# A change to a kernel

A Trainium2 kernel in raw Bass. Each change is traced through the code before it is run; then its result is given, and at the end why.

## The inputs

From the reference program:

~~~python
kernel_name = 'mk_adj_preln_d2_adj_r2_4ad4a1'
~~~

The reference program's inputs, by name, type and shape:

~~~text
x: float32 [16, 512, 384]
adj: float32 [16, 512, 512]
L0_gnn_Wl: float32 [2, 384, 384]
L0_gnn_bl: float32 [2, 384]
L0_gnn_Ws: float32 [2, 384, 384]
L0_gnn_bs: float32 [2, 384]
L0_gnn_Wr: float32 [2, 384, 384]
L0_gnn_br: float32 [2, 384]
L0_gnn_ln_w: float32 [2, 384]
L0_gnn_ln_b: float32 [2, 384]
L1_gnn_W_left: float32 [2, 384, 384]
L1_gnn_W_right: float32 [2, 384, 384]
L1_gnn_W_lin: float32 [2, 384, 384]
L1_gnn_b_lin: float32 [2, 384]
L1_gnn_ln_a: float32 [2, 384]
L1_gnn_ln_b: float32 [2, 384]
~~~

## The kernel

This version passes the check below. Parts that the changes do not touch are left out, as marked.

~~~python
from contextlib import ExitStack
import concourse.bass as bass
from concourse import mybir
ALU = mybir.AluOpType
ACT = mybir.ActivationFunctionType
AX_X = mybir.AxisListType.X
F32 = mybir.dt.float32
F32R = mybir.dt.float32r
P = 128
LAYERS = 4
SOFT, EXPL, BOTH = (0, 1), (2, 3), (0, 1, 2, 3)
PLAIN, MAXED = (0,), (1,)
NORM_EPS, ATT_EPS, SOFT_EPS, EXP_EPS = 1e-5, 1e-10, 1e-12, 1e-3
# ... lines 14 to 19 left out
        nxt, none_next = (l + 1) % LAYERS, last and l == LAYERS - 1
# ... lines 21 to 36 left out
    it, earlier = it if isinstance(it, tuple) else (it, 0)
    return (it, earlier + int(turns))
class Signal:
    def __init__(self, ctx, nc, name, keys, step=1, ahead=0, lead=0):
        self.sem = ctx.enter_context(nc.semaphore(name))
        self.index = {k: n for n, k in enumerate(keys)}
        assert len(self.index) == len(keys)
        self.turn, self.step, self.ahead, self.lead = len(keys), step, ahead, lead
# ... lines 45 to 47 left out
    def at(self, it, key, back=0):
        it, earlier = it if isinstance(it, tuple) else (it, 0)
        return (it + 1) * (self.turn * self.step) + (self.index[key] + 1 - back + (self.lead - earlier) * self.turn) * self.step
def program(nc, x, adj, adj_t, wl, bl, ws, bs, wr, br, ln_w, ln_b, w_left, w_right, w_lin, b_lin, ln_a, ln_b2, norm_t, out):
    G, S, D = x.shape
    NT, NC, PAIRS = S // P, D // P, G // 2
    DX = D + 2
    SCALE = float(D) ** -0.5
# ... lines 56 to 59 left out
    def keys(section, layers, n, loop=LOOP):
        return [(b, l, i) for s, b, l in loop if s == section and l in layers for i in range(n)]
    def jobs_of(s, b, l):
        soft = l in SOFT
# ... lines 64 to 96 left out
        held, before = {}, {}
# ... lines 98 to 102 left out
    ROW_KEYS = [(b, l, t) for s, b, l in LOOP if l in SOFT and s in "EF" for t in ([0] if s == "E" else range(1, NT))]
    MAX_KEYS = [(b, l, t) for b, l, t in ROW_KEYS if l in MAXED]
    V_KEYS = [(b, l, i) for k, b, l, i in jobs if k == "V"]
    with ExitStack() as ctx:
        def sb(name, shape, dt=F32):
            return ctx.enter_context(nc.sbuf_tensor(name, shape, dt))
        def signal(name, k, step=1, ahead=0, lead=0):
            return Signal(ctx, nc, name, k, step, ahead, lead)
        bank = [ctx.enter_context(nc.psum_tensor(f"bank{i}", [P, 512], F32)) for i in range(8)]
        xin = [sb(f"xin{b}", [P, NT, D]) for b in range(2)]
        xs = [sb(f"x{b}", [P, NT, D]) for b in range(2)]
        adjs = [sb(f"adj{b}", [P, NT, S]) for b in range(2)]
        adjt = [sb(f"adjT{b}", [P, NT, S]) for b in range(2)]
# ... lines 116 to 119 left out
        htf = sb("hTf", [P, HRING, S])
        e = sb("e", [P, NT, S])
        upper = sb("upper", [P, NT, P])
        lower = sb("lower", [P, NT, P])
        athi = sb("attThi", [P, NT + 1, S], F32R)
        atlo = sb("attTlo", [P, NT + 1, S], F32R)
        vhi = sb("vhi", [P, 2 * NT, DX], F32R)
        vlo = sb("vlo", [P, 2 * NT, DX], F32R)
        mhi = vhi[:, :, :].rearrange("p a b -> p (a b)")[:, 0:2 * NC * S].rearrange("p (m s) -> p m s", s=S)
        mlo = vlo[:, :, :].rearrange("p a b -> p (a b)")[:, 0:2 * NC * S].rearrange("p (m s) -> p m s", s=S)
# ... lines 130 to 137 stand in the diff
        bias = sb("bias", [P, 3, D])
        gb = sb("gb", [P, 2, D])
        gbt = sb("gbT", [P, 2, 2, NC])
        ident = sb("ident", [P, P])
        m_up = sb("m_up", [P, P])
        m_lo = sb("m_lo", [P, P])
        half = sb("half", [P, 2, NT])
        stats = sb("stats", [P, NT, 6])
        xstats = sb("xstats", [P, NT, 6])
        carrier = sb("carrier", [P, 1])
# ... lines 148 to 154 stand in the diff
        adj_in = [signal(f"adj_in{b}", ["a"], 16, 1) for b in range(2)]
        adjt_in = [signal(f"adjT_in{b}", ["a"], 16, 1) for b in range(2)]
        w_in = [signal(f"w_in{s}", [1, 2, 3, 0], 16, 1) for s in range(3)]
        bias_in = [signal(f"bias_in{s}", [1, 2, 3, 0] if s == 2 else [1, 0], 16, 1) for s in range(3)]
# ... lines 159 to 161 left out
        full = {k: signal("full_" + k, ROW_KEYS if k == "U" else [(b, l, i) for kk, b, l, i in jobs if kk == k], 1,
                          {"T": NC, "U": 1}.get(k, 0))
                for k in ("T", "U", "M", "V", "HS", "D", "C", "UA", "UB")}
# ... lines 165 to 168 left out
        relu_done = signal("relu_done", keys("T", BOTH, NC), 1, NC)
        hthi_done = signal("hThi_done", keys("T", BOTH, NC), 1, NC)
        htlo_done = signal("hTlo_done", keys("T", BOTH, NC), 1, NC)
        max_done = signal("max_done", MAX_KEYS)
        nmax_done = signal("nmax_done", MAX_KEYS)
        above_done = signal("above_done", keys("E", SOFT, 2), 1, 2)
        exp_done = signal("exp_done", keys("F", BOTH, NT))
        masked_done = signal("masked_done", keys("F", SOFT, NT))
        diag_done = signal("diag_done", keys("F", SOFT, NT))
# ... lines 178 to 188 stand in the diff
        dhi_done = signal("dhi_done", keys("D", SOFT, NT + 1))
        dlo_done = signal("dlo_done", keys("D", SOFT, NT + 1))
        mhi_done = signal("mhi_done", keys("E", EXPL, 2 * NC), lead=1)
        mlo_done = signal("mlo_done", keys("E", EXPL, 2 * NC))
        adjr_done = signal("adjR_done", keys("E", (2,), 1))
        adjl_done = signal("adjL_done", keys("E", EXPL, 1))
        adjl2_done = signal("adjL2_done", keys("E", EXPL, 1))
        right_done = signal("right_done", keys("F", EXPL, NT))
        left_done = signal("left_done", keys("F", EXPL, NT))
        scores_done = signal("scores_done", keys("F", EXPL, NT))
        weighted_done = signal("weighted_done", keys("F", EXPL, NT))
# ... lines 200 to 215 stand in the diff
        affine_done = signal("affine_done", keys("R", BOTH, NT), lead=3)
        resid_done = signal("resid_done", keys("R", BOTH, NT))
        x_keys = [(b, 0 if s == "X" else 1, t) for s, b, l in LOOP if s in "XN" for t in range(NT)]
# ... lines 219 to 222 left out
        xva_done = signal("xva_done", x_one, 1, 2)
        xroot_done = signal("xroot_done", x_one, 1, 2)
        xoff_done = signal("xoff_done", x_one, 1, 2)
# ... lines 226 to 232 stand in the diff
        def e_turn(it, b, l):
            return ago(it, (b, l) == (0, 0))
        def turns(eng, run, own, split_w=None):
            for s in own:
                s.credit(eng)
            for s in AHEAD:
                run(*s, -1, None)
            if split_w:
                for s in range(3):
                    split_w(s, 0, -1)
            for s in LOOP:
                run(*s, 0, False)
            with eng.Fori(1, PAIRS - 1) as it:
                for s in LOOP:
                    run(*s, it, False)
            for s in LAST:
                run(*s, PAIRS - 1, True)
# ... lines 250 to 263 left out
        def _(sp):
# ... lines 265 to 270 left out
            def load_x(b, pair, h):
                rows = x[pair * 2 + b].rearrange("(t p) d -> p t d", p=P)
# ... lines 273 to 291 left out
            def run(s, b, l, it, last):
                nxt = (l + 1) % LAYERS
                if s == "F" and b == 0 and l in (0, 2):
                    prev = ago(it, l == 0)
                    sp.wait_ge(affine_done.sem, affine_done.at(prev, (1, 3 if l == 0 else 1, NT - 1)))
                    g_, b_ = (ln_w, ln_b) if l == 0 else (ln_a, ln_b2)
                    sp.dma_start(gb[:, 0, :], g_[1:2, :].partition_broadcast(P)).then_inc(gb_in.sem, 16)
                    sp.dma_start(gb[:, 1, :], b_[1:2, :].partition_broadcast(P)).then_inc(gb_in.sem, 16)
                if s == "F" and b == 0:
                    for w in range(3):
# ... lines 302 to 314 stand in the diff
                        sp.wait_ge(resid_done.sem, resid_done.at(it, (b, l, tiles.stop - 1)))
                        load_x(b, it + 1, h)
                if s == "R" and l == LAYERS - 1:
                    rows = out[it * 2 + b].rearrange("(t p) d -> p t d", p=P)
                    for h, tiles in enumerate(HALVES):
                        sp.wait_ge(resid_done.sem, resid_done.at(it, (b, l, tiles.stop - 1)))
                        sp.dma_start(rows[:, tiles, :], xs[b][:, tiles, :]).then_inc(stored[b].sem, 16)
# ... lines 322 to 326 left out
            with sp.Fori(1, PAIRS - 1) as it:
                for s in LOOP:
                    run(*s, it, False)
            for s in LAST:
                run(*s, PAIRS - 1, True)
            for b in range(2):
                sp.wait_ge(stored[b].sem, stored[b].at(PAIRS - 1, "o"))
        @block.tensor
        def _(pe):
            before = {False: occupants(LOOP), True: occupants(LAST)}
            def open_bank(job, it, last):
                if last is not None:
# ... lines 339 to 345 stand in the diff
            def split_product(dst, terms, ready=None):
                total = 3 * len(terms)
                k = 0
                for n, (shi, slo, rhi, rlo) in enumerate(terms):
                    if ready:
                        ready(n)
                    for a, c in ((shi, rhi), (shi, rlo), (slo, rhi)):
                        ins = pe.matmul(dst, a, c, start=(k == 0), stop=(k == total - 1))
                        k += 1
                return ins
            def wait_h(b, l, it):
                pe.wait_ge(hthi_done.sem, hthi_done.at(it, (b, l, NC - 1)))
# ... lines 358 to 361 left out
            def rows_times_w(job, b, t, s, it, last):
                dst = open_bank(job, it, last)
                cols = slice(t * P, (t + 1) * P)
                split_product(dst[:, 0:D], [(hthi[b][:, c, cols], htlo[b][:, c, cols], whi[:, s, c, :], wlo[:, s, c, :])
                                            for c in range(NC)]).then_inc(full[job[0]].sem, 1)
            def complete_scores(b, l, it):
                pe.wait_ge(above_done.sem, above_done.at(e_turn(it, b, l), (b, l, 1)))
                for t in range(1, NT):
                    dst = bank[bank_of[("U", b, l, t)]]
                    for j in range(min(t, NT - 2)):
                        ins = pe.transpose(dst[:, j * P:(j + 1) * P], (upper, lower)[j][:, t - 1 - j, :], ident[:, :])
                    ins.then_inc(full["U"].sem, 1)
            def run(s, b, l, it, last):
                soft = l in SOFT
                for job in jobs_of(s, b, l):
# ... lines 377 to 385 left out
                        ins.then_inc(full["T"].sem, 1)
# ... lines 387 to 395 left out
                            ins.then_inc(full["U"].sem, 1)
# ... lines 397 to 407 left out
                                                  for c in range(NC)]).then_inc(full["M"].sem, 1)
# ... lines 409 to 419 left out
                    if kind in ("UA", "UB"):
# ... lines 421 to 423 left out
                        cols = slice(i * P, (i + 1) * P)
                        dst = open_bank(job, it, last)
# ... lines 426 to 428 left out
                    if kind == "D":
# ... lines 430 to 434 left out
                        dst = open_bank(job, it, last)
                        for t in range(NT):
                            src = lower[:, t, :] if i == DIAG else upper[:, t, :] if t == i else e[:, t, i * P:(i + 1) * P]
                            ins = pe.transpose(dst[:, t * P:(t + 1) * P], src, ident[:, :])
                        ins.then_inc(full["D"].sem, 1)
                    if kind == "C" and soft:
                        cols = slice(i * P, (i + 1) * P)
                        dst = open_bank(job, it, last)
                        pairs = [(j, j) for j in range(i, NT)] + [(DIAG, NT + i)] + [(j, NT + j) for j in range(i)]
                        def parts_ready(k):
                            a = pairs[k][0]
                            pe.wait_ge(dhi_done.sem, dhi_done.at(it, (b, l, a)))
                            pe.wait_ge(dlo_done.sem, dlo_done.at(it, (b, l, a)))
# ... lines 448 to 457 stand in the diff
                        dst = open_bank(job, it, last)
                        def rows_ready(j):
                            pe.wait_ge(ahi_done.sem, ahi_done.at(it, (b, l, j)))
                            pe.wait_ge(alo_done.sem, alo_done.at(it, (b, l, j)))
                            pe.wait_ge(vhi_done.sem, vhi_done.at(it, (b, l, j)))
                            pe.wait_ge(vlo_done.sem, vlo_done.at(it, (b, l, j)))
                        split_product(dst[:, 0:DX], [(athi[:, j, cols], atlo[:, j, cols], linhi[:, j, :], linlo[:, j, :])
                                                     for j in range(NT)], rows_ready if i == 0 else None).then_inc(full["C"].sem, 1)
            pe.wait_ge(masks_done, 3)
            pe.wait_ge(const_done, 3)
            turns(pe, run, [*full.values(), row1_done])
        def source_of(kind, b, l, i):
            return bank[bank_of[(kind, b, l, i)]]
        @block.scalar
        def _(act):
            def split_w(s, l, it):
                act.wait_ge(w_in[s].sem, w_in[s].at(it, l))
# ... lines 475 to 482 stand in the diff
                    if last is not None and b == 1:
                        act.wait_ge(relu_done.sem, relu_done.at(ago(it, 1), (0, 0, NC - 1)))
                    if last is not None:
                        act.wait_ge(gain_done.sem, gain_done.at(ago(it, b), (b, LAYERS - 1, NT - 1)))
                src = xin[b] if ph == 0 else xs[b]
                for t in range(NT):
                    act.activation(n[:, t, :], src[:, t, :], ACT.Identity, bias=xvec["off"][:, b, ph, t:t + 1],
                                   scale=xvec["root"][:, b, ph, t:t + 1]).then_inc(xnorm_done.sem, 1)
            def normalise(b, l, it):
                act.wait_ge(off_done.sem, off_done.at(it, (b, l, 0)))
                for t in range(NT):
                    act.activation(n[:, t, :], n[:, t, :], ACT.Identity, bias=vecs["off"][:, b, l, t:t + 1],
                                   scale=vecs["rs"][:, b, l, t:t + 1]).then_inc(norm_done.sem, 1)
            def softmax_exp(b, l, t, it):
                act.wait_ge(nmax_done.sem, nmax_done.at(e_turn(it, b, l) if t == 0 else it, (b, l, t)))
                act.activation(e[:, t, :], source_of("U", b, l, t)[:, :], ACT.Exp, bias=vecs["nmax"][:, b, l, t:t + 1],
                               scale=SCALE, accum_out=vecs["esum"][:, b, l, t:t + 1]).then_inc(exp_done.sem, 1)
            def plain_exp(b, l, t, it):
                act.wait_ge(full["U"].sem, full["U"].at(e_turn(it, b, l) if t == 0 else it, (b, l, t)))
                act.activation(e[:, t, :], source_of("U", b, l, t)[:, :], ACT.Exp, scale=SCALE,
                               accum_out=vecs["esum"][:, b, l, t:t + 1]).then_inc(exp_done.sem, 1)
# ... lines 504 to 514 left out
            def run(s, b, l, it, last):
# ... lines 516 to 523 left out
                        act.wait_ge(full["T"].sem, full["T"].at(it, (b, l, c)))
# ... lines 525 to 531 left out
                            act.activation(htf[:, relu_done.index[(b, l, c)] % HRING, :], source_of("T", b, l, c)[:, :], ACT.Relu).then_inc(relu_done.sem, 1)
                if s == "E" and not soft:
                    for i in range(2 * NC):
                        act.wait_ge(full["M"].sem, full["M"].at(it, (b, l, i)))
                        act.activation(mhi[:, i, :], source_of("M", b, l, i)[:, :], ACT.Copy).then_inc(mhi_done.sem, 1)
# ... lines 537 to 540 left out
                    act.wait_ge(full["U"].sem, full["U"].at(it, (b, l, 0)))
# ... lines 542 to 570 left out
                if s == "D" and l in MAXED:
                    for i in range(NT + 1):
                        act.wait_ge(full["D"].sem, full["D"].at(it, (b, l, i)))
                        act.activation(athi[:, i, :], source_of("D", b, l, i)[:, :], ACT.Copy).then_inc(dhi_done.sem, 1)
                if s == "K":
                    if b == 1:
                        k, i = ("HS", NT - 1) if soft else ("V", NT - 1)
# ... lines 578 to 605 stand in the diff
            def weigh(b, l, t, it):
                dve.wait_ge(exp_done.sem, exp_done.at(it, (b, l, t)))
                dve.tensor_tensor(e[:, t, :], e[:, t, :], adjt[b][:, t, :], ALU.mult).then_inc(weighted_done.sem, 1)
# ... lines 609 to 621 left out
                dve.tensor_scalar(xvec["va"][:, b, ph, :], xmv[:, b, ph, :, 1], NORM_EPS, None, ALU.add).then_inc(xva_done.sem, 1)
            def row_max(b, l, t, it):
                dve.wait_ge(full["U"].sem, full["U"].at(it, (b, l, t)))
                dve.tensor_reduce(vecs["rmax"][:, b, l, t:t + 1], source_of("U", b, l, t)[:, :], AX_X, ALU.max).then_inc(max_done.sem, 1)
                dve.wait_ge(max_done.sem, max_done.at(it, (b, l, t)))
                dve.tensor_scalar(vecs["nmax"][:, b, l, t:t + 1], vecs["rmax"][:, b, l, t:t + 1], -SCALE, None,
                                  ALU.mult).then_inc(nmax_done.sem, 1)
# ... lines 629 to 633 left out
                                         vecs["diag"][:, b, l, t:t + 1]).then_inc(diag_done.sem, 1)
# ... lines 635 to 641 left out
                dve.scalar_tensor_tensor(out=xvec["off"][:, b, ph, :], in0=xmv[:, b, ph, :, 0], scalar=-1.0,
                                         in1=xvec["root"][:, b, ph, :], op0=ALU.mult, op1=ALU.mult).then_inc(xoff_done.sem, 1)
# ... lines 644 to 654 left out
            def run(s, b, l, it, last):
# ... lines 656 to 673 left out
                        dve.tensor_tensor(mlo[:, i, :], source_of("M", b, l, i)[:, :], mhi[:, i, :].bitcast(F32),
                                          ALU.subtract).then_inc(mlo_done.sem, 1)
# ... lines 676 to 681 left out
                if s == "F" and soft:
                    if l in PLAIN:
# ... lines 684 to 689 left out
                    if (b, l) == (0, 0) and not in_first(it):
                        offset_x(1, 0, x_turn(it, 1, 0))
# ... lines 692 to 708 stand in the diff
                            for tile in {NT: (0, 1), NT + 1: (2, 3)}.get(i, ()):
                                stats_x(*beside, tile, x_turn(it, *beside))
                            if i == NT + 2:
                                aggregate_x(*beside, x_turn(it, *beside))
                        if l in PLAIN and 1 <= i <= NT:
                            diagonal_parts(b, l, i - 1, it)
                        if l in PLAIN and i > NT:
                            plain_att_lo(b, l, i - NT - 1, it)
                        if l in MAXED and i >= NT:
                            diagonal_parts(b, l, i - NT, it)
# ... lines 719 to 725 stand in the diff
                    for t in range(NT):
                        lo = t * P
                        dve.wait_ge(full["UA"].sem, full["UA"].at(it, (b, l, t)))
                        if t == 0:
                            dve.wait_ge(ahi_done.sem, ahi_done.at(it, (b, l, 0), 1))
                        ua, ub = (source_of(k, b, l, t) for k in ("UA", "UB"))
                        if t == 0:
                            dve.tensor_tensor(e[:, t, 0:P], ua[:, P:2 * P], adjs[b][:, t, 0:P], ALU.mult)
                            dve.tensor_tensor(lower[:, t, :], ua[:, 0:P], upper[:, t, :], ALU.mult).then_inc(left_done.sem, 1)
                            dve.wait_ge(full["UB"].sem, full["UB"].at(it, (b, l, t)))
                            dve.tensor_tensor(e[:, t, P:S], ub[:, 0:S - P], adjs[b][:, t, P:S], ALU.mult).then_inc(right_done.sem, 1)
                        elif t < NT - 1:
# ... lines 738 to 740 left out
                            off = group_width("UB", t) - (S - lo)
# ... lines 742 to 758 left out
                if s == "H" and l in PLAIN:
                    plain_att_lo(b, l, NT - 1, it)
                    plain_att_lo(b, l, DIAG, it)
                if s == "H" and soft:
                    dve.wait_ge(bias_in[2].sem, bias_in[2].at(w_turn(it, l), l))
# ... lines 764 to 785 stand in the diff
                        dve.tensor_tensor(atlo[:, i, :], source_of("D", b, l, i)[:, :], athi[:, i, :].bitcast(F32),
                                          ALU.subtract).then_inc(dlo_done.sem, 1)
                if s == "K":
                    if soft:
# ... lines 790 to 810 stand in the diff
                    dve.wait_ge(stats_done.sem, stats_done.at(it, (b, l, NT - 1)))
                    dve.tensor_copy(carrier[:, :], stats[:, NT - 1, 0:1])
                    for t in range(NT):
# ... lines 814 to 839 stand in the diff
                    if b == 1 and none_left(l, last):
                        aggregate_x(1, 0, it)
                if s == "R" and last and (b, l) == (1, LAYERS - 1):
# ... lines 843 to 848 left out
            dve.memset(half[:, 0, :], 0.5).then_inc(const_done, 1)
            dve.memset(half[:, 1, :], -0.5).then_inc(const_done, 1)
# ... lines 851 to 858 stand in the diff
        def _(pool):
# ... lines 860 to 870 stand in the diff
                                   ALU.pow).then_inc(xroot_done.sem, 1)
            def affine(b, l, it):
                pool.wait_ge(gb_in.sem, gb_in.at(it, l))
                for t in range(NT):
                    pool.wait_ge(gain_done.sem, gain_done.at(it, (b, l, t)))
                    pool.tensor_tensor(hs[:, t, :], hs[:, t, :], gb[:, 1, :], ALU.add).then_inc(affine_done.sem, 1)
# ... lines 877 to 879 left out
            def run(s, b, l, it, last):
                soft = l in SOFT
# ... lines 882 to 885 left out
                if s == "T":
                    for c in range(NC):
                        pool.wait_ge(hthi_done.sem, hthi_done.at(it, (b, l, c)))
                        pool.tensor_tensor(htlo[b][:, c, :], htf[:, relu_done.index[(b, l, c)] % HRING, :], hthi[b][:, c, :].bitcast(F32),
                                           ALU.subtract).then_inc(htlo_done.sem, 1)
                if s == "F" and soft:
# ... lines 892 to 898 stand in the diff
                            pool.wait_ge(lower_done.sem, lower_done.at(it, (b, l, t)))
                            pool.tensor_tensor(blk, blk, m_lo[:, :], ALU.mult).then_inc(upper_done.sem, 1)
                        if l in MAXED and i < NT:
                            pool.wait_ge(masked_done.sem, masked_done.at(it, (b, l, i)))
                            pool.tensor_tensor(upper[:, i, :], diagonal(e)[i], m_up[:, :], ALU.mult).then_inc(upper_done.sem, 1)
                if s == "E" and not soft:
                    if l == 2:
                        pool.wait_ge(masked_done.sem, masked_done.at(it, (b, 1, NT - 1)))
                        for blk in diagonal(adjs[b]):
                            ins = pool.tensor_tensor(blk, blk, m_up[:, :], ALU.mult)
                        ins.then_inc(adjr_done.sem, 1)
# ... lines 910 to 912 left out
                        pool.wait_ge(full["D"].sem, full["D"].at(it, (1, 1, NT)))
                    for t, blk in enumerate(diagonal(adjt[b])):
                        ins = pool.tensor_tensor(upper[:, t, :], blk, m_up[:, :], ALU.mult)
                    ins.then_inc(adjl_done.sem, 1)
                    pool.wait_ge(adjl_done.sem, adjl_done.at(it, (b, l, 0)))
                    for t, blk in enumerate(diagonal(adjt[b])):
                        ins = pool.tensor_tensor(upper[:, t, :], blk, upper[:, t, :], ALU.subtract)
                    ins.then_inc(adjl2_done.sem, 1)
                if s == "F" and not soft:
                    for t in range(NT):
                        if t == 2 and beside:
                            root_x(*beside, it)
# ... lines 925 to 942 stand in the diff
                    if b == 1:
                        split_w(2, (l + 1) % LAYERS, it)
                if s == "R" and last and (b, l) == (1, LAYERS - 1):
# ... lines 946 to 951 left out
            for m, op, sign in ((ident, ALU.is_equal, 1), (m_up, ALU.is_gt, 1), (m_lo, ALU.is_gt, -1)):
                pool.affine_select(out=m[:, :], in_=m[:, :], compare_op=op, fill=0.0, base=0,
# ... lines 954 to 960 stand in the diff
def kernel(**inputs):
    import numpy as _np
    import concourse.bacc as _bacc
# ... lines 964 to 985 left out
~~~

## The check

Each version is built for the chip and then run in the instruction-level simulator with its race detector on. The run must end, and the outputs must be finite and agree with the reference within bounds. A version can fail by a data race, a semaphore race, a deadlock, NaN or inf, wrong values, a read of memory that it has not written, or a refusal by the build. The simulator fills memory that was never written with NaN and refuses most reads of bytes that still belong to an earlier tile.

## Change 1, to the kernel above

~~~diff
--- before.py
+++ after.py
@@ -130,8 +130,7 @@
         linhi = sb("linhi", [P, NT, DX], F32R)
         linlo = sb("linlo", [P, NT, DX], F32R)
         hs = sb("hs", [P, NT, D])
-        RING = 4
-        biased = sb("biased", [P, RING, D])
+        sums = sb("sums", [P, NT, 2])
         whi = sb("whi", [P, 3, NC, D], F32R)
         wlo = sb("wlo", [P, 3, NC, D], F32R)
         wraw = sb("wraw", [P, 3, NC, D])
@@ -148,7 +147,7 @@
         diag_scratch = sb("diag_scratch", [P, P])
         mv = sb("mv", [P, 2, LAYERS, NT, 2])
         vecs = {k: sb(k, [P, 2, LAYERS, NT]) for k in
-                ("rmax", "nmax", "esum", "dsum", "diag", "den", "rec", "rec2", "va", "vb", "root", "rs", "off")}
+                ("rmax", "nmax", "esum", "diag", "den", "rec", "va", "vb", "root", "rs", "off")}
         xmv = sb("xmv", [P, 2, 2, NT, 2])
         xvec = {k: sb("x" + k, [P, 2, 2, NT]) for k in ("va", "root", "off")}
         x_in = [[signal(f"x_in{b}_{h}", ["x"], 16, 1) for h in range(2)] for b in range(2)]
@@ -178,11 +177,12 @@
         upper_done = signal("upper_done", keys("F", SOFT, NT))
         lower_done = signal("lower_done", keys("F", SOFT, NT))
         den_done = signal("den_done", keys("H", SOFT, 1))
-        rec_done = signal("rec_done", keys("H", MAXED, 1))
-        rec2_done = signal("rec2_done", keys("H", MAXED, 1))
         ones_done = signal("ones_done", [0])
-        row_den_done = signal("row_den_done", keys("K", PLAIN, NT))
-        biased_done = signal("biased_done", V_KEYS)
+        row_den_done = signal("row_den_done", keys("K", SOFT, NT))
+        left_den_done = signal("left_den_done", keys("K", SOFT, NT))
+        sums_done = signal("sums_done", keys("K", BOTH, NT))
+        left_bias_done = signal("left_bias_done", keys("K", SOFT, NT), lead=6)
+        right_bias_done = signal("right_bias_done", keys("K", SOFT, NT), lead=6)
         vhi_done = signal("vhi_done", V_KEYS)
         vlo_done = signal("vlo_done", V_KEYS)
         hs_done = signal("hs_done", keys("H", SOFT, NT))
@@ -200,16 +200,14 @@
         ahi_done = signal("ahi_done", keys("F", EXPL, NT), lead=2)
         alo_done = signal("alo_done", keys("F", EXPL, NT))
         rsum_done = signal("rsum_done", keys("K", EXPL, NT), lead=5)
-        rrec_done = signal("rrec_done", keys("K", EXPL, NT), lead=5)
-        ctx_done = signal("ctx_done", keys("K", SOFT, NT))
-        ectx_done = signal("ectx_done", keys("K", EXPL, NT), lead=4)
+        ctx_done = signal("ctx_done", keys("K", BOTH, NT), lead=4)
         stats_done = signal("stats_done", keys("K", BOTH, NT))
         aggr_done = signal("aggr_done", keys("K", BOTH, NT))
         va_done = signal("va_done", keys("K", BOTH, 1))
         vb_done = signal("vb_done", keys("K", SOFT, 1))
         root_done = signal("root_done", keys("K", BOTH, 1))
         eps_done = signal("eps_done", keys("K", EXPL, 1))
-        rs_done = signal("rs_done", keys("K", (1, 2, 3), 1))
+        rs_done = signal("rs_done", keys("K", EXPL, 1))
         off_done = signal("off_done", keys("K", BOTH, 1))
         norm_done = signal("norm_done", keys("K", BOTH, NT))
         gain_done = signal("gain_done", keys("R", BOTH, NT))
@@ -226,7 +224,7 @@
         xnorm_done = signal("xnorm_done", [(b, ph, t) for b, ph in z_one for t in range(NT)], 1, NT)
         whi_done = [signal(f"whi_done{s}", [1, 2, 3, 0], 1, 1) for s in range(3)]
         wlo_done = [signal(f"wlo_done{s}", [1, 2, 3, 0], 1, 1) for s in range(3)]
-        empties = {"T": relu_done, "U": exp_done, "M": mlo_done, "V": biased_done, "HS": hs_done,
+        empties = {"T": relu_done, "U": exp_done, "M": mlo_done, "V": vlo_done, "HS": hs_done,
                    "D": dlo_done, "UA": left_done, "UB": right_done}
         def w_turn(it, l):
             return ago(it, l == 0)
@@ -302,13 +300,10 @@
                         sp.wait_ge(whi_done[w].sem, whi_done[w].at(w_turn(it, l), l))
                         sp.wait_ge(wlo_done[w].sem, wlo_done[w].at(w_turn(it, l), l))
                         load_w(w, nxt, it)
-                if s == "H" and b == 1:
-                    if l in SOFT:
-                        sp.wait_ge(hs_done.sem, hs_done.at(it, (1, l, NT - 1)))
-                    else:
-                        sp.wait_ge(biased_done.sem, biased_done.at(it, (1, l, NT - 1)))
+                if s == "L" and b == 1:
+                    sp.wait_ge(ctx_done.sem, ctx_done.at(it, (1, l, NT - 1)))
                     for w in range(3):
-                        if w == 2 or nxt in SOFT:
+                        if (w == 2 or nxt in SOFT) and not (last and l == LAYERS - 1):
                             load_bias(w, nxt)
                 if s == "R" and l == 1 and not last:
                     for h, tiles in enumerate(HALVES):
@@ -339,7 +334,7 @@
                     (k, b, l, i), turn = before[last][job]
                     if (k, b, l) == ("U", 0, 0):
                         turn -= 1
-                    s = empties[k] if k != "C" else ctx_done if l in SOFT else ectx_done
+                    s = empties[k] if k != "C" else ctx_done
                     if not (k == "M" and job[0] in ("UA", "UB")):
                         pe.wait_ge(s.sem, s.at(ago(it, turn), (b, l, i)))
                 return bank[bank_of[job]]
@@ -448,10 +443,9 @@
                             if k == 0:
                                 pe.wait_ge(vhi_done.sem, vhi_done.at(it, (b, l, 2 * NT - 1)))
                                 pe.wait_ge(vlo_done.sem, vlo_done.at(it, (b, l, 2 * NT - 1)))
-                        width = DX if l in PLAIN else D
                         if i == 0 and (b, l) == (0, 0):
                             pe.wait_ge(ones_done.sem, ones_done.at(it, 0))
-                        split_product(dst[:, 0:width], [(athi[:, a, cols], atlo[:, a, cols], vhi[:, v, 0:width], vlo[:, v, 0:width])
+                        split_product(dst[:, 0:DX], [(athi[:, a, cols], atlo[:, a, cols], vhi[:, v, :], vlo[:, v, :])
                                                         for a, v in pairs], parts_ready if i == 0 else None).then_inc(full["C"].sem, 1)
                     if kind == "C" and not soft:
                         cols = slice(i * P, (i + 1) * P)
@@ -475,8 +469,8 @@
                 act.activation(whi[:, s], wraw[:, s], ACT.Copy).then_inc(whi_done[s].sem, 1)
             def value_hi(b, l, i, it):
                 dst = vhi[:, i, 0:D] if l in SOFT else linhi[:, i, 0:D]
-                act.wait_ge(biased_done.sem, biased_done.at(it, (b, l, i)))
-                act.activation(dst, biased[:, biased_done.index[(b, l, i)] % RING, :], ACT.Copy).then_inc(vhi_done.sem, 1)
+                act.wait_ge(full["V"].sem, full["V"].at(it, (b, l, i)))
+                act.activation(dst, source_of("V", b, l, i)[:, 0:D], ACT.Copy).then_inc(vhi_done.sem, 1)
             def normalise_x(b, ph, it, last):
                 act.wait_ge(xoff_done.sem, xoff_done.at(x_turn(it, b, ph), (b, ph)))
                 if ph == 0:
@@ -578,28 +572,16 @@
                         act.wait_ge(full[k].sem, full[k].at(it, (b, l, i)))
                         for w in range(3):
                             split_w(w, (l + 1) % LAYERS, it)
-                    if last and (b, l) == (1, 3):
-                        act.wait_ge(gain_done.sem, gain_done.at(it, (0, 3, NT - 1)))
-                    if not soft:
-                        for t in range(NT):
-                            act.wait_ge(rrec_done.sem, rrec_done.at(it, (b, l, t)))
-                            act.activation(n[:, t, :], source_of("C", b, l, t)[:, 0:D], ACT.Copy,
-                                           scale=vecs["rec"][:, b, l, t:t + 1]).then_inc(ectx_done.sem, 1)
                 if s == "L" and not (l in EXPL and b == 0 or l in (1, 2) and b == 1):
                     normalise(b, l, it)
             act.wait_ge(gbt_in, 16)
-            turns(act, run, [relu_done, above_done, exp_done, vhi_done, dhi_done, mhi_done, ahi_done, ectx_done, norm_done, xnorm_done, *whi_done], split_w)
+            turns(act, run, [relu_done, above_done, exp_done, vhi_done, dhi_done, mhi_done, ahi_done, norm_done, xnorm_done, *whi_done], split_w)
         @block.vector
         def _(dve):
-            def add_bias(b, l, i, it):
-                slot = i // NT if l in SOFT else 2
-                dve.wait_ge(full["V"].sem, full["V"].at(it, (b, l, i)))
-                if i % NT == 0:
-                    dve.wait_ge(bias_in[slot].sem, bias_in[slot].at(w_turn(it, l), l))
-                dve.wait_ge(vhi_done.sem, vhi_done.at(it, (b, l, i), RING))
-                dve.wait_ge(vlo_done.sem, vlo_done.at(it, (b, l, i), RING))
-                dve.tensor_tensor(biased[:, biased_done.index[(b, l, i)] % RING, :], source_of("V", b, l, i)[:, 0:D],
-                                  bias[:, slot, :], ALU.add).then_inc(biased_done.sem, 1)
+            def value_lo(b, l, i, it):
+                hi, dst = (vhi[:, i, 0:D], vlo[:, i, 0:D]) if l in SOFT else (linhi[:, i, 0:D], linlo[:, i, 0:D])
+                dve.wait_ge(vhi_done.sem, vhi_done.at(it, (b, l, i)))
+                dve.tensor_tensor(dst, source_of("V", b, l, i)[:, 0:D], hi.bitcast(F32), ALU.subtract).then_inc(vlo_done.sem, 1)
             def att_lo(b, l, t, it):
                 dve.wait_ge(ahi_done.sem, ahi_done.at(it, (b, l, t)))
                 dve.tensor_tensor(atlo[:, t, :], e[:, t, :], athi[:, t, :].bitcast(F32), ALU.subtract).then_inc(alo_done.sem, 1)
@@ -692,17 +674,17 @@
                     for t in range(1, NT if l in MAXED else 1):
                         row_max(b, l, t, it)
                     for i in range(2 * NT):
-                        add_bias(b, l, i, it)
+                        value_lo(b, l, i, it)
                         if i == 0 and (b, l) == (0, 0):
-                            dve.memset(vhi[:, :, D:DX].bitcast(F32), 1.0)
+                            for side in range(2):
+                                rows = slice(side * NT, (side + 1) * NT)
+                                dve.memset(vhi[:, rows, D + side:D + side + 1].bitcast(F32), 1.0)
+                                dve.memset(vhi[:, rows, D + 1 - side:D + 2 - side].bitcast(F32), 0.0)
                             dve.memset(vlo[:, :, D:DX].bitcast(F32), 0.0).then_inc(ones_done.sem, 1)
-                        if i < NT and l in PLAIN:
+                        if i < NT:
                             dve.wait_ge(exp_done.sem, exp_done.at(it, (b, l, i)))
-                            dve.tensor_tensor(e[:, i, :], e[:, i, :], adjt[b][:, i, :], ALU.mult).then_inc(masked_done.sem, 1)
-                        elif i < NT:
-                            dve.wait_ge(exp_done.sem, exp_done.at(it, (b, l, i)))
-                            dve.tensor_tensor_reduce(e[:, i, :], e[:, i, :], adjs[b][:, i, :], 1.0, 0.0, ALU.mult, ALU.add,
-                                                     v["dsum"][:, i:i + 1]).then_inc(masked_done.sem, 1)
+                            dve.tensor_tensor(e[:, i, :], e[:, i, :], (adjt if l in PLAIN else adjs)[b][:, i, :],
+                                              ALU.mult).then_inc(masked_done.sem, 1)
                         if guest and 1 <= i <= NT:
                             residual(guest[0], guest[1], i - 1, guest[2])
                         if beside:
@@ -719,7 +701,7 @@
                     if beside:
                         offset_x(*beside, x_turn(it, *beside))
                 if s == "F" and not soft:
-                    add_bias(b, l, 0, it)
+                    value_lo(b, l, 0, it)
                     if l == 2:
                         dve.wait_ge(adjr_done.sem, adjr_done.at(it, (b, l, 0)))
                     dve.wait_ge(adjl2_done.sem, adjl2_done.at(it, (b, l, 0)))
@@ -764,22 +746,16 @@
                     for t in range(NT):
                         dve.wait_ge(full["HS"].sem, full["HS"].at(it, (b, l, t)))
                         dve.tensor_tensor(hs[:, t, :], source_of("HS", b, l, t)[:, 0:D], bias[:, 2, :], ALU.add).then_inc(hs_done.sem, 1)
-                    if l in PLAIN:
-                        dve.wait_ge(diag_done.sem, diag_done.at(it, (b, l, NT - 1)))
-                    dve.scalar_tensor_tensor(out=v["den"], in0=v["esum"], scalar=ATT_EPS, in1=v["diag" if l in PLAIN else "dsum"],
+                    dve.wait_ge(diag_done.sem, diag_done.at(it, (b, l, NT - 1)))
+                    dve.scalar_tensor_tensor(out=v["den"], in0=v["esum"], scalar=ATT_EPS, in1=v["diag"],
                                              op0=ALU.mult, op1=ALU.add).then_inc(den_done.sem, 1)
-                if s == "H" and l in MAXED:
-                    dve.wait_ge(den_done.sem, den_done.at(it, (b, l, 0)))
-                    dve.reciprocal(v["rec"], v["den"]).then_inc(rec_done.sem, 1)
-                    dve.wait_ge(rec_done.sem, rec_done.at(it, (b, l, 0)))
-                    dve.tensor_tensor(v["rec2"], v["rec"], v["rec"], ALU.mult).then_inc(rec2_done.sem, 1)
                 if s == "H" and not soft:
-                    add_bias(b, l, 1, it)
+                    value_lo(b, l, 1, it)
                     weigh(b, l, NT - 1, it)
                     att_lo(b, l, NT - 2, it)
-                    add_bias(b, l, 2, it)
+                    value_lo(b, l, 2, it)
                     att_lo(b, l, NT - 1, it)
-                    add_bias(b, l, 3, it)
+                    value_lo(b, l, 3, it)
                 if s == "D" and l in MAXED:
                     for i in range(NT + 1):
                         dve.wait_ge(dhi_done.sem, dhi_done.at(it, (b, l, i)))
@@ -790,21 +766,36 @@
                         dve.wait_ge(hs_done.sem, hs_done.at(it, (b, l, NT - 1)))
                         dve.wait_ge(diag_done.sem, diag_done.at(it, (b, l, NT - 1)))
                         dve.wait_ge(den_done.sem, den_done.at(it, (b, l, 0)))
+                        for w in range(2):
+                            dve.wait_ge(bias_in[w].sem, bias_in[w].at(w_turn(it, l), l))
+                    else:
+                        dve.wait_ge(bias_in[2].sem, bias_in[2].at(w_turn(it, l), l))
                     for t in range(NT):
                         dve.wait_ge(full["C"].sem, full["C"].at(it, (b, l, t)))
-                        if l in PLAIN:
-                            dve.tensor_tensor(v["rec"][:, t:t + 1], source_of("C", b, l, t)[:, D:D + 1], v["den"][:, t:t + 1],
-                                              ALU.add).then_inc(row_den_done.sem, 1)
+                        c = source_of("C", b, l, t)
                         if soft:
+                            dve.tensor_tensor(v["rec"][:, t:t + 1], c[:, D:D + 1], v["den"][:, t:t + 1], ALU.add).then_inc(left_den_done.sem, 1)
+                            dve.tensor_copy(sums[:, t, :], c[:, D:DX]).then_inc(sums_done.sem, 1)
+                            dve.wait_ge(left_den_done.sem, left_den_done.at(it, (b, l, t)))
+                            dve.tensor_tensor(v["rec"][:, t:t + 1], c[:, D + 1:DX], v["rec"][:, t:t + 1], ALU.add).then_inc(row_den_done.sem, 1)
                             dve.scalar_tensor_tensor(out=n[:, t, :], in0=hs[:, t, :], scalar=v["diag"][:, t:t + 1],
-                                                     in1=source_of("C", b, l, t)[:, 0:D], op0=ALU.mult, op1=ALU.add).then_inc(ctx_done.sem, 1)
+                                                     in1=c[:, 0:D], op0=ALU.mult, op1=ALU.add).then_inc(ctx_done.sem, 1)
+                            dve.wait_ge(sums_done.sem, sums_done.at(it, (b, l, t)))
                             dve.wait_ge(ctx_done.sem, ctx_done.at(it, (b, l, t)))
+                            dve.scalar_tensor_tensor(out=n[:, t, :], in0=bias[:, 0, :], scalar=sums[:, t, 0:1], in1=n[:, t, :],
+                                                     op0=ALU.mult, op1=ALU.add).then_inc(left_bias_done.sem, 1)
+                            dve.wait_ge(left_bias_done.sem, left_bias_done.at(it, (b, l, t)))
+                            dve.scalar_tensor_tensor(out=n[:, t, :], in0=bias[:, 1, :], scalar=sums[:, t, 1:2], in1=n[:, t, :],
+                                                     op0=ALU.mult, op1=ALU.add).then_inc(right_bias_done.sem, 1)
+                            dve.wait_ge(right_bias_done.sem, right_bias_done.at(it, (b, l, t)))
                         else:
-                            dve.tensor_scalar(v["den"][:, t:t + 1], source_of("C", b, l, t)[:, D:D + 1], ATT_EPS, None,
-                                              ALU.add).then_inc(rsum_done.sem, 1)
-                            dve.wait_ge(rsum_done.sem, rsum_done.at(it, (b, l, t)))
-                            dve.reciprocal(v["rec"][:, t:t + 1], v["den"][:, t:t + 1]).then_inc(rrec_done.sem, 1)
-                            dve.wait_ge(ectx_done.sem, ectx_done.at(it, (b, l, t)))
+                            dve.tensor_copy(sums[:, t, 0:1], c[:, D:D + 1]).then_inc(sums_done.sem, 1)
+                            dve.tensor_scalar(v["den"][:, t:t + 1], c[:, D:D + 1], ATT_EPS, EXP_EPS,
+                                              ALU.add, ALU.mult).then_inc(rsum_done.sem, 1)
+                            dve.wait_ge(sums_done.sem, sums_done.at(it, (b, l, t)))
+                            dve.scalar_tensor_tensor(out=n[:, t, :], in0=bias[:, 2, :], scalar=sums[:, t, 0:1], in1=c[:, 0:D],
+                                                     op0=ALU.mult, op1=ALU.add).then_inc(ctx_done.sem, 1)
+                            dve.wait_ge(ctx_done.sem, ctx_done.at(it, (b, l, t)))
                         dve.bn_stats(stats[:, t, :], n[:, t, :]).then_inc(stats_done.sem, 1)
                         if b == 1 and none_left(l, last):
                             stats_x(1, 0, t, it)
@@ -814,26 +805,20 @@
                         dve.bn_aggr(mv[:, b, l, t, :], stats[:, t, :]).then_inc(aggr_done.sem, 1)
                     dve.wait_ge(aggr_done.sem, aggr_done.at(it, (b, l, NT - 1)))
                     mean, var = mv[:, b, l, :, 0], mv[:, b, l, :, 1]
-                    if l in PLAIN:
+                    if soft:
                         dve.wait_ge(row_den_done.sem, row_den_done.at(it, (b, l, NT - 1)))
                         dve.scalar_tensor_tensor(out=v["va"], in0=v["rec"], scalar=SOFT_EPS, in1=v["rec"],
                                                  op0=ALU.mult, op1=ALU.mult).then_inc(va_done.sem, 1)
                         dve.wait_ge(va_done.sem, va_done.at(it, (b, l, 0)))
                         dve.tensor_tensor(v["vb"], var, v["va"], ALU.add).then_inc(vb_done.sem, 1)
                         dve.wait_ge(root_done.sem, root_done.at(it, (b, l, 0)))
-                    elif soft:
-                        dve.tensor_tensor(v["va"], var, v["rec2"], ALU.mult).then_inc(va_done.sem, 1)
-                        dve.wait_ge(va_done.sem, va_done.at(it, (b, l, 0)))
-                        dve.tensor_scalar(v["vb"], v["va"], SOFT_EPS, None, ALU.add).then_inc(vb_done.sem, 1)
-                        dve.wait_ge(root_done.sem, root_done.at(it, (b, l, 0)))
-                        dve.tensor_tensor(v["rs"], v["root"], v["rec"], ALU.mult).then_inc(rs_done.sem, 1)
                     else:
                         dve.tensor_scalar(v["va"], var, float(D) / (D - 1), None, ALU.mult).then_inc(va_done.sem, 1)
+                        dve.wait_ge(rsum_done.sem, rsum_done.at(it, (b, l, NT - 1)))
                         dve.wait_ge(root_done.sem, root_done.at(it, (b, l, 0)))
-                        dve.tensor_scalar(v["vb"], v["root"], EXP_EPS, None, ALU.add).then_inc(eps_done.sem, 1)
+                        dve.tensor_tensor(v["vb"], v["root"], v["den"], ALU.add).then_inc(eps_done.sem, 1)
                         dve.wait_ge(eps_done.sem, eps_done.at(it, (b, l, 0)))
                         dve.reciprocal(v["rs"], v["vb"]).then_inc(rs_done.sem, 1)
-                    if l not in PLAIN:
                         dve.wait_ge(rs_done.sem, rs_done.at(it, (b, l, 0)))
                     dve.scalar_tensor_tensor(out=v["off"], in0=mean, scalar=-1.0, in1=v["rs"],
                                              op0=ALU.mult, op1=ALU.mult).then_inc(off_done.sem, 1)
@@ -851,8 +836,8 @@
             dve.memset(linhi[:, :, D:DX].bitcast(F32), 1.0).then_inc(const_done, 1)
             dve.memset(linlo[:, :, D:DX].bitcast(F32), 0.0).then_inc(const_done, 1)
             dve.wait_ge(masks_done, 3)
-            turns(dve, run, [hthi_done, max_done, nmax_done, masked_done, diag_done, lower_done, den_done, rec_done, rec2_done, biased_done, ones_done, row_den_done,
-                             hs_done, dlo_done, mlo_done, right_done, left_done, weighted_done, gain_done, alo_done, rsum_done, rrec_done, ctx_done,
+            turns(dve, run, [hthi_done, max_done, nmax_done, masked_done, diag_done, lower_done, den_done, vlo_done, sums_done, left_den_done, left_bias_done, right_bias_done, ones_done, row_den_done,
+                             hs_done, dlo_done, mlo_done, right_done, left_done, weighted_done, gain_done, alo_done, rsum_done, ctx_done,
                              stats_done, aggr_done, va_done, vb_done, eps_done, rs_done, off_done, resid_done,
                              xstats_done, xaggr_done, xva_done, xoff_done])
         @block.gpsimd
@@ -860,11 +845,6 @@
             def split_w(s, l, it):
                 pool.wait_ge(whi_done[s].sem, whi_done[s].at(it, l))
                 pool.tensor_tensor(wlo[:, s], wraw[:, s], whi[:, s].bitcast(F32), ALU.subtract).then_inc(wlo_done[s].sem, 1)
-            def value_lo(b, l, i, it):
-                hi, dst = (vhi[:, i, 0:D], vlo[:, i, 0:D]) if l in SOFT else (linhi[:, i, 0:D], linlo[:, i, 0:D])
-                pool.wait_ge(vhi_done.sem, vhi_done.at(it, (b, l, i)))
-                pool.tensor_tensor(dst, biased[:, biased_done.index[(b, l, i)] % RING, :], hi.bitcast(F32),
-                                   ALU.subtract).then_inc(vlo_done.sem, 1)
             def root_x(b, ph, it):
                 pool.wait_ge(xva_done.sem, xva_done.at(it, (b, ph)))
                 pool.tensor_tensor(xvec["root"][:, b, ph, :], xvec["va"][:, b, ph, :], half[:, 1, :],
@@ -892,7 +872,6 @@
                     for i in range(2 * NT):
                         if i == 2 * NT - 1 and beside:
                             root_x(*beside, x_turn(it, *beside))
-                        value_lo(b, l, i, it)
                         if l in PLAIN and 1 <= i <= NT:
                             t, blk = i - 1, diagonal(e)[i - 1]
                             pool.wait_ge(diag_done.sem, diag_done.at(it, (b, l, t)))
@@ -925,18 +904,13 @@
                         blk = diagonal(e)[t]
                         pool.wait_ge(right_done.sem, right_done.at(it, (b, l, t)))
                         pool.tensor_tensor(blk, blk, lower[:, t, :], ALU.add).then_inc(scores_done.sem, 1)
-                        if t == 0:
-                            value_lo(b, l, 0, it)
-                if s == "H" and not soft:
-                    for t in range(1, NT):
-                        value_lo(b, l, t, it)
                 if s == "K":
                     if b == 1:
                         split_w(0, (l + 1) % LAYERS, it)
                         split_w(1, (l + 1) % LAYERS, it)
                     src = vb_done if soft else va_done
                     pool.wait_ge(src.sem, src.at(it, (b, l, 0)))
-                    pool.tensor_tensor(vecs["rs" if l in PLAIN else "root"][:, b, l, :], vecs["vb" if soft else "va"][:, b, l, :],
+                    pool.tensor_tensor(vecs["rs" if soft else "root"][:, b, l, :], vecs["vb" if soft else "va"][:, b, l, :],
                                        half[:, 1 if soft else 0, :], ALU.pow).then_inc(root_done.sem, 1)
                     if b == 1 and none_left(l, last):
                         root_x(1, 0, it)
@@ -954,7 +928,7 @@
                                    pattern=[[sign, P]], channel_multiplier=-sign).then_inc(masks_done, 1)
             pool.wait_ge(masks_done, 3)
             pool.wait_ge(const_done, 4)
-            turns(pool, run, [htlo_done, upper_done, vlo_done, adjr_done, adjl_done, adjl2_done, scores_done,
+            turns(pool, run, [htlo_done, upper_done, adjr_done, adjl_done, adjl2_done, scores_done,
                               root_done, affine_done, xroot_done, *wlo_done], split_w)
 _NAMES = ["L0_gnn_Wl", "L0_gnn_bl", "L0_gnn_Ws", "L0_gnn_bs", "L0_gnn_Wr", "L0_gnn_br", "L0_gnn_ln_w", "L0_gnn_ln_b",
           "L1_gnn_W_left", "L1_gnn_W_right", "L1_gnn_W_lin", "L1_gnn_b_lin", "L1_gnn_ln_a", "L1_gnn_ln_b"]
~~~

### Trace

1. Hunks in order.
- `biased` and RING go; `sums` [P, NT, 2] arrives. `dsum` and `rec2` leave `vecs`.
- Signals: `rec_done`, `rec2_done`, `biased_done`, `rrec_done`, `ectx_done` go. `left_den_done`, `sums_done`, `left_bias_done`, `right_bias_done` arrive. `ctx_done` covers BOTH, `row_den_done` SOFT, `rs_done` EXPL.
- V banks are freed by `vlo_done`, C banks by `ctx_done`.
- SP: the bias reload moves from section H to section L and waits on `ctx_done`; the last load is dropped.
- PE: the soft C product is DX wide for both soft layers.
- ACT: `value_hi` reads the V bank; the EXPL copy out of C goes.
- DVE: `value_lo` replaces `add_bias`; ones are split into two columns; masking is plain; `den` uses `diag`; K adds row sum times bias; the statistics change.
- Pool: `value_lo` goes; `root` becomes `rs` for all soft layers.

2. Algebra of the bias. A(V + 1b) equals AV + rowsum(A)·b. For soft C, `pairs` puts vhi rows 0..NT-1 on the left product and NT..2NT-1 on the right. The memset gives side 0 column D = 1 and D+1 = 0, and side 1 the reverse. So `c[:, D]` is the left sum and `c[:, D+1]` the right sum, matched by `bias[:, 0]` with `sums[..., 0:1]` and `bias[:, 1]` with `sums[..., 1:2]`. The diagonal part uses `hs`, already biased with slot 2. The values agree.

3. Soft denominator. `den` = ATT_EPS·esum + diag; the two additions to `rec` add the off-diagonal sums. For MAXED the former `dsum` was the whole masked row, now diag + left + right. `diagonal_parts(b, l, i - NT, it)` runs for i = NT..2NT-1 and increments `diag_done`, and H waits for NT-1. Variance plus SOFT_EPS·rec² to the power -0.5 is the unscaled form of the old one.

4. EXPL statistics. With r = rowsum + ATT_EPS, `den` = r·EXP_EPS and rs = 1/(root + den). The old (c/r - mean/r)/(std/r + eps) is the same quantity. `rsum_done` is waited for before `vb`; `eps_done` and `rs_done` follow.

5. Are ones still present for layer 1? `mhi` aliases `vhi` flat, but only EXPL layers write it. The memset is at (0, 0) each turn, and soft value writes cover 0:D. The EXPL writes would destroy live V data of (1, 1) as well if they came before its C, so the alias needs them later anyway. The section table is left out.

6. V bank. ACT waits `full["V"]`, reads, increments `vhi_done`; DVE waits `vhi_done` before reading the same bank, and PE reopens on `vlo_done`. The two readers never overlap. Each subtraction has one PSUM input, and its output is in SBUF. That closes the bank collision question.

7. Can `value_lo` now deadlock? On DVE, EXPL F starts with `value_lo(b, l, 0, it)`, which needs ACT's `value_hi` 0. Scores need `right_done`, later on DVE. If ACT placed `value_hi` 0 after the exponential of t = 0, there would be a cycle. ACT's lines 542 to 570 are left out, so this stays unproved. For soft, DVE's wait for vhi i precedes its masking of row i; ACT's order there is also unseen.

8. K soft, one t, PSUM side. `left_den` reads column D, `sums` copies two columns, `left_den_done` is waited for before `rec` is read back, then `row_den`, then `ctx_done` after reading 0:D. PE may reopen the C bank at `ctx_done`; every reader of the bank precedes it on DVE, whose queue is strict FIFO. The later bias instructions read only `bias`, `sums` and `n`. Their chain on `n` is guarded by `ctx_done`, `left_bias_done` and `right_bias_done`, so `bn_stats` reads the final value.

9. Who overwrites `bias`, and after what? SP at section L, b == 1: `sp.wait_ge(ctx_done.sem, ctx_done.at(it, (1, l, NT - 1)))`, then `load_bias(w, nxt)` for w = 2, and for 0 and 1 when `nxt in SOFT`. Take l = 0: nxt = 1 is soft, so slots 0, 1 and 2 are all reloaded.
   DVE at (1, 0, NT - 1) runs `in1=c[:, 0:D] ... .then_inc(ctx_done.sem, 1)`, then waits for `ctx_done` itself, and only then issues `in0=bias[:, 0, :]` with `left_bias_done`, waits again, and issues `in0=bias[:, 1, :]` with `right_bias_done`.
   The increment that releases SP therefore precedes two reads of the rows that SP's DMAs write.

10. Does something else hold SP? The printed SP waits around L are on affine, whi/wlo, resid and stored signals. The next section waiting for weights is F with b = 0, after L(1, 0). No printed SP line names `left_bias_done` or `right_bias_done`. The body of `load_bias` is in left-out, unchanged lines, which cannot name signals created by this change. DVE's own `bias_in` wait for this layer was met before the t loop and orders only the previous load. So the DMA into slot 0 or 1 and the last DVE reads are unordered. DMA latency near 2 µs may keep the values right in time, but it is not a semaphore order.

11. Other layers. l = 1 reloads only slot 2, read by the `hs` additions before `ctx_done`: ordered. l = 2 reloads slot 2, whose EXPL read is the very instruction that increments `ctx_done`: ordered. l = 3 reloads all; slots 0 and 1 were last read in layer 1. The one gap is l = 0, b = 1, met in the first pair.

12. `n` in EXPL K is now written by DVE. The gain reads run on DVE as well. Gain (0, 3), for which the removed ACT wait stood, must already have preceded DVE's K(1, 3), since that section waited for ACT's `ectx_done`.

13. Weighing. The arithmetic holds and the bank handoffs are ordered. A cycle through unseen ACT order is only possible. The certain fault on the printed lines is the bias reload released by `ctx_done` while soft layer 0 of b = 1 still has to read bias rows 0 and 1. The forecast is a data race reported in the first pair.

Verdict before the run: it fails with a data race (chance of passing: 7 in 100).

### Result

The version failed with a data race.

~~~text
RaceCondition: Single-core race (core 0)
READ(bias) without proper synchronization with prior op WRITE(bias) that updates bias_in0 to 48, but this READ only waited on bias_in0 >= 32. The prior op is SDMA packets on HWDGE queue of SP (qSPDynamicHW) engines 0,1,2,3,4,5,6,7,8,9,10,11,12,13,14,15 (#20 on engine 0).
Prior Instruction I-89 :  SP DMACopy wait:S[ctx_done]>=168 out=[dt.float32@bias_set:[[1152, 128], [1, 384]]] in=[dt.float32@in_L0_gnn_bl_dram_set+384:[[0, 128], [1, 384]]] queue=qSPDynamicHW mode=Copy oob_is_err=True cce_op=AluOpType.bypass single_packet=False ant_dge_precooked=True  update:S[bias_in0]+=16
Current Instruction I-9499 : DVE TensorScalarPtr wait:S[ctx_done]>=168 out=[dt.float32@n_set+1152:[[1536, 128], [1, 384]]] in=[dt.float32@bias_set:[[1152, 128], [1, 384]], dt.float32@sums_set+6:[[8, 128], [1, 1]], dt.float32@n_set+1152:[[1536, 128], [1, 384]]] op0=AluOpType.mult reverse0=False op1=AluOpType.add reverse1=False apply_transpose=False is_tensor_scalar_addr=False is_scalar_tensor_tensor=True is_tensor_tensor_scan=False negate_second_output=False  update:S[left_bias_done]++1
~~~

## Trying a fix

Steps 9 to 11 found it: I-89 is SP's reload of `bias` slot 0 at `ctx_done` 168, key (1, 0, NT - 1), and I-9499 is DVE's read incrementing `left_bias_done`. Slot 1 has the same exposure, so SP needs `right_bias_done`, the last read, for soft layers.

~~~diff
--- before.py
+++ after.py
@@ -302,5 +302,6 @@
                         load_w(w, nxt, it)
                 if s == "L" and b == 1:
-                    sp.wait_ge(ctx_done.sem, ctx_done.at(it, (1, l, NT - 1)))
+                    read = right_bias_done if l in SOFT else ctx_done
+                    sp.wait_ge(read.sem, read.at(it, (1, l, NT - 1)))
                     for w in range(3):
                         if (w == 2 or nxt in SOFT) and not (last and l == LAYERS - 1):
~~~

`right_bias_done` follows DVE's waits on `ctx_done` and `left_bias_done` for the same tile, so all three slots have been read before SP reloads them. EXPL layers keep `ctx_done`, whose own instruction is the read. The signal is already credited by DVE and no DVE step before it needs the new load, so the wait adds no visible cycle. The main risk is step 7: a hidden deadlock in the EXPL order of `value_hi`. Chance of passing: 77 in 100.

The patched version passed the check.

The run confirms that the new wait orders the reload after the soft reads and that steps 5, 7 and 12 hid no failure under the checker; the patched version was not run on a chip. The patch cures the fault. At l = 1 it orders more than is needed: SP reloads slot 2 alone there, whose reads end before `ctx_done`, yet it now waits for `right_bias_done`. No printed line shows another place to mend.

## Why change 1 failed

The rule comes from the message: a read may not run unordered with a DMA write of the same bytes. A release signal must therefore be carried by the last read, or by something after it.

Before the change SP waited in section H for `hs_done` in soft layers. `add_bias` read slots 0 and 1 earlier on DVE, in F, and the `hs` addition that carries `hs_done` read slot 2, so that signal covered all three.

A chip has no order there either. The Trainium skill's page "DMA: Bandwidth & Descriptors" gives about 0.6 µs to first byte on SP's path, so layer 1's bias could enter layer 0's rows. Whether it would was not run.

The trace in hindsight. Step 9 decided it, and step 11 rightly confined the gap to l = 0, b = 1. That the other layers are ordered follows from the code, not from the message.

Step 7 left ACT's order in lines 542 to 570 open, step 5 the section table, and step 12 partly rests on the unseen section order. The patched version keeps those lines and passes, so under the checker no deadlock or further race comes from them.

Step 10's remark on latency was not run, and it is weak: the roughly 2 µs is mostly completion latency, so bytes can land well before it has passed.

To carry over. When a change adds or moves reads of a buffer that is reloaded, or changes what the reload waits for, check on every path that the reload is ordered after the last read of the old contents, whichever signal carries that order.
